# Query and key stacks of the score product moved from split F32R to scaled split FP16, with measured units, a scaled maxima row and a spread stacking schedule

A Trainium2 kernel in raw Bass, reviewed for correctness before it was run.

## The reference

~~~python
import numpy as np
import jax
import jax.numpy as jnp
def _softmax(x, axis=-1):
    return jax.nn.softmax(x, axis=axis)
def _gelu(x):
    return jax.nn.gelu(x, approximate=True)
def _silu(x):
    return jax.nn.silu(x)
def _sigmoid(x):
    return jax.nn.sigmoid(x)
def _layernorm(x, axis=-1, eps=1e-05):
    m = jnp.mean(x, axis=axis, keepdims=True)
    v = jnp.var(x, axis=axis, keepdims=True)
    return (x - m) / jnp.sqrt(v + eps)
def _scatter_add(tgt, idx, src, axis=0):
    return tgt.at[idx].add(src)
def _segment_sum(src, seg, n):
    return jax.ops.segment_sum(src, seg, n)
kernel_name = 'mk_macaron_d1_jaxref_r8_b58ce0'
def setup_inputs(seed: int=0):
    np.random.seed(seed)
    _w = jnp.asarray
    def _L0_attn_setup():
        import jax, jax.numpy as jnp
        import numpy as np
        D_MODEL, N_HEADS, N_KV, HEAD_DIM, D_LAT = (128, 8, 2, 128, 32)
        N_REP = N_HEADS // N_KV
        B, T = (2, 256)
        key = jax.random.key(seed)
        ks = jax.random.split(key, 8)
        s = lambda fan_in: 1.0 / np.sqrt(fan_in)
        return {'x': jax.random.normal(ks[0], (B, T, D_MODEL), jnp.float32), 'wq': jax.random.normal(ks[1], (D_MODEL, N_HEADS * HEAD_DIM), jnp.float32) * s(D_MODEL), 'wk_down': jax.random.normal(ks[2], (D_MODEL, N_KV * D_LAT), jnp.float32) * s(D_MODEL), 'wv_down': jax.random.normal(ks[3], (D_MODEL, N_KV * D_LAT), jnp.float32) * s(D_MODEL), 'wk_up': jax.random.normal(ks[4], (D_LAT, HEAD_DIM), jnp.float32) * s(D_LAT), 'wv_up': jax.random.normal(ks[5], (D_LAT, HEAD_DIM), jnp.float32) * s(D_LAT), 'wo': jax.random.normal(ks[6], (N_HEADS * HEAD_DIM, D_MODEL), jnp.float32) * s(N_HEADS * HEAD_DIM)}
    _L0_attn_in = _L0_attn_setup()
    def _L0_ffn_setup():
        import jax, jax.numpy as jnp
        import numpy as np
        TOP_K = 2
        EPS = 1e-10
        key = jax.random.key(seed)
        k1, k2, k3, k4 = jax.random.split(key, 4)
        B, S, H, E = (4, 256, 128, 8)
        tokens = jax.random.normal(k1, (B, S, H), dtype=jnp.float32)
        router_w = jax.random.normal(k2, (E, H), dtype=jnp.float32) * (1.0 / np.sqrt(H))
        router_b = jax.random.normal(k3, (E,), dtype=jnp.float32) * 0.01
        expert_weights = jax.random.normal(k4, (E, H, H), dtype=jnp.float32) * (1.0 / np.sqrt(H))
        return {'tokens': tokens, 'router_w': router_w, 'router_b': router_b, 'expert_weights': expert_weights}
    _L0_ffn_in = _L0_ffn_setup()
    _d = {'L0_attn_x': _L0_attn_in['x'], 'L0_attn_wq': _L0_attn_in['wq'], 'L0_attn_wk_down': _L0_attn_in['wk_down'], 'L0_attn_wv_down': _L0_attn_in['wv_down'], 'L0_attn_wk_up': _L0_attn_in['wk_up'], 'L0_attn_wv_up': _L0_attn_in['wv_up'], 'L0_attn_wo': _L0_attn_in['wo'], 'L0_ffn_router_w': _L0_ffn_in['router_w'], 'L0_ffn_router_b': _L0_ffn_in['router_b'], 'L0_ffn_expert_weights': _L0_ffn_in['expert_weights']}
    _x0 = _d['L0_attn_x']
    _d['L0_attn_x'] = jax.random.normal(jax.random.fold_in(jax.random.key(seed), 1), (4, 1024, 128), dtype=_x0.dtype)
    del _x0
    return _d
def reference(L0_attn_x, L0_attn_wq, L0_attn_wk_down, L0_attn_wv_down, L0_attn_wk_up, L0_attn_wv_up, L0_attn_wo, L0_ffn_router_w, L0_ffn_router_b, L0_ffn_expert_weights):
    def _L0_attn_ref(x, wq, wk_down, wv_down, wk_up, wv_up, wo):
        import jax, jax.numpy as jnp
        import numpy as np
        D_MODEL, N_HEADS, N_KV, HEAD_DIM, D_LAT = (128, 8, 2, 128, 32)
        N_REP = N_HEADS // N_KV
        B, T = (2, 256)
        Bq, Tq, _ = x.shape
        scale = HEAD_DIM ** (-0.5)
        q = (x @ wq).reshape(Bq, Tq, N_KV, N_REP, HEAD_DIM)
        k_lat = (x @ wk_down).reshape(Bq, Tq, N_KV, D_LAT)
        v_lat = (x @ wv_down).reshape(Bq, Tq, N_KV, D_LAT)
        k = jnp.einsum('bkhl,ld->bkhd', k_lat, wk_up)
        v = jnp.einsum('bkhl,ld->bkhd', v_lat, wv_up)
        scores = jnp.einsum('bqhrd,bkhd->bhrqk', q, k) * scale
        causal = jnp.tril(jnp.ones((Tq, Tq), dtype=bool))
        scores = jnp.where(causal, scores, jnp.finfo(scores.dtype).min)
        probs = jax.nn.softmax(scores, axis=-1)
        y = jnp.einsum('bhrqk,bkhd->bqhrd', probs, v)
        y = y.reshape(Bq, Tq, N_HEADS * HEAD_DIM)
        return y @ wo
    def _L0_ffn_ref(tokens, router_w, router_b, expert_weights):
        import jax, jax.numpy as jnp
        import numpy as np
        TOP_K = 2
        EPS = 1e-10
        B, S, H = tokens.shape
        E = expert_weights.shape[0]
        logits = jnp.einsum('bsh,eh->bse', tokens, router_w) + router_b
        probs = jax.nn.softmax(logits, axis=-1)
        top_p, top_i = jax.lax.top_k(probs, TOP_K)
        w = top_p / (jnp.sum(top_p, axis=-1, keepdims=True) + EPS)
        x = tokens.reshape(-1, H)
        idx = top_i.reshape(-1, TOP_K)
        wf = w.reshape(-1, TOP_K)
        y_all = jnp.einsum('nh,ehd->ned', x, expert_weights)
        y_k = jnp.take_along_axis(y_all, idx[:, :, None], axis=1)
        out = jnp.einsum('nk,nkh->nh', wf, y_k)
        acc = jnp.clip(jnp.sum(wf, axis=-1), EPS, None)
        out = (out / acc[:, None]).reshape(B, S, H)
        scale = 1.0 + jnp.sum(w, axis=-1, keepdims=True) * EPS
        return out * scale
    x = L0_attn_x
    x = x + 0.5 * _L0_ffn_ref(_layernorm(x, axis=-1), L0_ffn_router_w, L0_ffn_router_b, L0_ffn_expert_weights)
    x = x + _L0_attn_ref(_layernorm(x, axis=-1), L0_attn_wq, L0_attn_wk_down, L0_attn_wv_down, L0_attn_wk_up, L0_attn_wv_up, L0_attn_wo)
    x = x + 0.5 * _L0_ffn_ref(_layernorm(x, axis=-1), L0_ffn_router_w, L0_ffn_router_b, L0_ffn_expert_weights)
    return x
_drawn_inputs = setup_inputs
def setup_inputs(seed=0):
    import zlib
    import numpy as np
    out = dict(_drawn_inputs(seed))
    spreads = {}
    factors = {}
    for name, (base, spread) in spreads.items():
        noise = np.random.default_rng([zlib.crc32(name.encode()), seed]).standard_normal(out[name].shape)
        drawn = base * np.exp(spread * noise) if base else spread * noise
        out[name] = jnp.asarray(drawn.astype(out[name].dtype))
    for name, factor in factors.items():
        out[name] = (out[name] * factor).astype(out[name].dtype)
    return out
~~~

## The kernel before

This version passed the check below.

Parts that the change does not touch are left out, as marked.

~~~python
from collections import defaultdict, namedtuple
from contextlib import ExitStack
import concourse.bass as bass
from concourse import mybir
F32 = mybir.dt.float32
F32R = mybir.dt.float32r
BF16 = mybir.dt.bfloat16
ALU = mybir.AluOpType
ACT = mybir.ActivationFunctionType
AX = mybir.AxisListType
NB, T, D = 4, 1024, 128
P = 128
NT = T // P
CH = 512
NC = T // CH
TC = CH // P
NN = NB * NC
NE = 8
NH, NKV, DL = 8, 2, 32
NR = NH // NKV
SCALE = float(D) ** -0.5
LN_EPS = 1e-5
EPS = 1e-10
MASKED = -1e30
MROW = 3 * DL
KROWS = MROW + 2
QUADS = [(c, g) for c in range(NC) for g in range(NKV)]
NQ = len(QUADS)
QTILES = [TC * (c + 1) for c, g in QUADS]
QSTART = [NR * sum(QTILES[:q]) for q in range(NQ)]
NS = NR * sum(QTILES)
NG = sum(QTILES)
GSTART = [sum(QTILES[:q]) for q in range(NQ)]
NALL = NB * NS
NMX, NST, NFB = 2, 2, 2
MX, ST, OB, DB, FB = 0, 2, 4, 5, 6
NPG = 4
PV_LAG = 3
HALF = NE // 2
STAT_STEPS = 7
GATE_STEPS = 27
N_DMA = 16
CONST_STEPS = 9
Pace = namedtuple("Pace", "bn stats stat_slots power xn xt xt_step logits route route_slots y "
                          "bn_1 stats_1 power_1 xn_1 xt_1 key query query_step value")
QUICK = Pace(bn=0, stats=1, stat_slots=2, power=3, xn=4, xt=7, xt_step=0, logits=10, route=11, route_slots=4, y=16,
             bn_1=4, stats_1=14, power_1=16, xn_1=17, xt_1=20, key=23, query=24, query_step=1, value=27)
WIDE = Pace(bn=0, stats=3, stat_slots=2, power=6, xn=9, xt=14, xt_step=2, logits=20, route=23, route_slots=6, y=33,
            bn_1=4, stats_1=14, power_1=17, xn_1=19, xt_1=22, key=26, query=27, query_step=2, value=31)
PER_TILE = 3
Unit = namedtuple("Unit", "f index n count start pace")
FRONT = [Unit(0, 0, 0, 1, -70, QUICK), Unit(0, 1, 1, 1, -46, QUICK)] \
    + [Unit(0, b + 1, b * NC, NC, (b - 1) * NS - 11, WIDE) for b in range(1, NB)]
BACK = [Unit(1, b, b * NC, NC, (b + 1) * NS + (48 if b < NB - 2 else 14), WIDE) for b in range(NB - 1)] \
    + [Unit(1, NB - 1, NN - 2, 1, NALL - NS + 60, QUICK), Unit(1, NB, NN - 1, 1, NALL + 11, QUICK)]
UNITS = sorted(FRONT + BACK, key=lambda u: u.start + u.pace.y)
UNIT = {(u.f, u.n + i): u for u in UNITS for i in range(u.count)}
TILES = [(u.f, u.n + i, t) for u in UNITS for i in range(u.count) for t in range(TC)]
TILE = {k: i for i, k in enumerate(TILES)}
LO, HI = -72, NALL + 48
# ... lines 61 to 66 left out
PLAN = defaultdict(list)
for _u in UNITS:
# ... lines 69 to 74 left out
    for _i in range(_u.count):
# ... lines 76 to 93 left out
        if _u.f:
            PLAN["store", _y + TC * PER_TILE + 4].append(_n)
            continue
        PLAN["load", _y + TC * PER_TILE + 1].append(_n)
        PLAN["stats_1", _y + _p.stats_1].append(_n)
        PLAN["power_1", _y + _p.power_1].append(_n)
        for _h in range(2):
            PLAN["xn_1", _y + _p.xn_1 + _h].append((1, _n, _h))
        PLAN["xt_1", _y + _p.xt_1].append((1, _n))
        PLAN["xhi_1", _y + _p.xt_1 + 1].append((1, _n))
        PLAN["xlo_1", _y + _p.xt_1 + 2].append((1, _n))
        PLAN["key", _y + _p.key].append(_n)
        PLAN["key_parts", _y + _p.key + 1].append(_n)
        for _g in range(NKV):
            PLAN["query", _y + _p.query + _g * _p.query_step].append((_n, _g))
            PLAN["query_parts", _y + _p.query + _g * _p.query_step + 1].append((_n, _g))
        PLAN["value", _y + _p.value].append(_n)
        PLAN["value_copy", _y + _p.value + 1].append(_n)
for _n in range(NN):
    for _t in range(TC):
        PLAN["join", join_slot(_n) + _t].append((_n, _t))
    PLAN["joined", join_slot(_n) + TC].append(_n)
def quad_of(ls):
    return max(q for q in range(NQ) if QSTART[q] <= ls)
def score(n):
    b, ls = divmod(n, NS)
    q = quad_of(ls)
    j, r = divmod(ls - QSTART[q], NR)
    return b, q, j, r, max(0, j - TC * QUADS[q][0]) * P
def on_diagonal(q, j):
    return j >= TC * QUADS[q][0]
def group_end(b, q, j):
    return b * NS + QSTART[q] + NR * j + NR - 1
GROUPS = [(b, q, j) for b in range(NB) for q in range(NQ) for j in range(QTILES[q])]
GROUP = {g: i for i, g in enumerate(GROUPS)}
# ... lines 129 to 137 left out
MAXIMA = [(b, q) + m for b in range(NB) for q in range(NQ) for m in max_blocks(q)]
# ... lines 139 to 146 left out
MAX_AT = {}
# ... lines 148 to 154 left out
ROW_AT, END_AT, PV_AT = {}, {}, {}
# ... lines 156 to 160 left out
MX_USES, FB_HOME = [], {}
NOBODY = (None, LO)
FB_HELD = {FB + _i: NOBODY for _i in range(NFB)}
FB_EXTRA = {ST + _i: NOBODY for _i in range(NST)}
# ... lines 165 to 170 left out
for _s in range(LO, HI):
    if _s == 0:
        SCORES_AFTER = [FB_EXTRA[ST + _i][0] for _i in range(NST)]
        FB_EXTRA = {ST + _i: (("scores", NALL), NALL) for _i in range(NST)}
# ... lines 175 to 196 left out
MX_USE = {u: i for i, u in enumerate(MX_USES)}
# ... lines 198 to 200 left out
def macaron(nc, x, wq, wk_down, wv_down, wk_up, wv_up, wo, router_w, router_b, experts, out):
    ctx = ExitStack()
    with ctx:
        def sb(name, shape, dt=F32):
            return ctx.enter_context(nc.sbuf_tensor(name, shape, dt))
        def sem(name):
            return ctx.enter_context(nc.semaphore(name))
        def sems(name, n):
            return [sem(f"{name}{i}") for i in range(n)]
        bank = [ctx.enter_context(nc.psum_tensor(f"bank{i}", [P, CH], F32)) for i in range(8)]
        ident = sb("ident", [P, P])
        ident_b = sb("ident_b", [P, P], BF16)
        mask_qk = sb("mask_qk", [P, P], BF16)
        mask_kq = sb("mask_kq", [P, P], BF16)
        ones = sb("ones", [P, DL])
        rank = sb("rank", [P, NE])
        half_power = sb("half_power", [P, NT])
        rb_sb = sb("rb_sb", [P, NE])
        upT = sb("upT", [P, 2 * DL])
        aq_hi = sb("aq_hi", [P, NH * DL], F32R)
        aq_lo = sb("aq_lo", [P, NH * DL], F32R)
        down_hi = sb("down_hi", [P, 2 * NKV * DL], F32R)
        down_lo = sb("down_lo", [P, 2 * NKV * DL], F32R)
        we_hi = sb("we_hi", [P, NE * D], F32R)
        we_lo = sb("we_lo", [P, NE * D], F32R)
        rw_parts = sb("rw_parts", [P, 2 * NE], F32R)
        wo_lat = sb("wo_lat", [P, NKV, D])
        x0 = sb("x0", [P, NC, TC, D])
        x1 = sb("x1", [P, 2, NT, D])
        x2 = sb("x2", [P, 2 * NC, TC, D])
        prob = sb("prob", [P, NPG, NR, CH])
        den_t = sb("den_t", [P, CH])
        r_t = sb("r_t", [P, CH])
        wq_sb, wo_sb = (x2[:, i * NC:(i + 1) * NC].rearrange("p c t d -> p (c t) d") for i in range(2))
        wqT = x1[:, 1]
        wk_up_sb, wv_up_sb, rw_sb = den_t[0:DL, 0:D], den_t[0:DL, D:2 * D], den_t[0:NE, 2 * D:3 * D]
        down_sb = r_t[:, 0:2 * NKV * DL]
        we_sb = prob[:, 0].rearrange("p r q -> p (r q)")[:, 0:NE * D]
        stats = sb("stats", [P, 3, NN * TC, 6])
# ... lines 240 to 244 left out
        xn = sb("xn", [P, 4, TC, D])
        xT_hi = sb("xT_hi", [P, 4, CH], F32R)
        xT_lo = sb("xT_lo", [P, 4, CH], F32R)
        g_l = sb("g_l", [P, NT, NE])
        g_s = sb("g_s", [P, NT, NE])
        g_e = sb("g_e", [P, NT, NE])
        g_1 = sb("g_1", [P, NT, NE])
        g_r = sb("g_r", [P, 5, NT])
        gate = sb("gate", [P, 2, 2, NT, NE])
        scaled = sb("scaled", [P, 2, HALF, D])
        dve_sum = sb("dve_sum", [P, 2, 3, D])
        pair_sum = sb("pair_sum", [P, 2, 2, D])
        q_hi = sb("q_hi", [P, 2, NKV, CH], F32R)
        q_lo = sb("q_lo", [P, 2, NKV, CH], F32R)
        k_hi = sb("k_hi", [NKV * DL, 2, CH], F32R)
        k_lo = sb("k_lo", [NKV * DL, 2, CH], F32R)
        q_stack = sb("q_stack", [KROWS, NC, NH, CH], F32R)
        k_stack = sb("k_stack", [KROWS, 2, NKV, T], F32R)
        v_lat = sb("v_lat", [P, 2, NT, NKV, DL])
        m_part = sb("m_part", [P, 2, 2, NR, TC])
        m_fin = sb("m_fin", [P, 2, NR, TC])
        mT_hi = sb("mT_hi", [NR * TC, 2, P], F32R)
        mT_lo = sb("mT_lo", [NR * TC, 2, P], F32R)
        rec = sb("rec", [P, CH // DL])
        o_sb = sb("o_sb", [P, CH])
        yT = sb("yT", [P, NKV, T])
        small_loaded = sem("small_loaded")
        we_loaded = sem("we_loaded")
        rb_loaded = sem("rb_loaded")
        wq_loaded = sem("wq_loaded")
        wo_loaded = sem("wo_loaded")
        const_step = sem("const_step")
        set_up = sem("set_up")
        prep_pe = sem("prep_pe")
        prep_act = sem("prep_act")
        prep_dve = sem("prep_dve")
        x_loaded = sems("x_loaded", 2)
        bn_done = sems("bn_done", 3)
        stat_step = sems("stat_step", 3)
        rstd_step = sems("rstd_step", 3)
        xn_ready = sems("xn_ready", 3)
        xT_psum = sems("xT_psum", 3)
        xhi_ready = sems("xhi_ready", 3)
# ... lines 288 to 321 left out
        STACK_DMAS = 3 * (NR + 1)
        def cols(c):
            return slice(c * CH, (c + 1) * CH)
        def xt_home(l, n):
# ... lines 326 to 335 left out
        def route_bank(u):
# ... lines 337 to 341 left out
            return home[:, 0:nt * 2 * NE].rearrange("p (t e) -> p t e", t=nt), part, small
        def mx_bank(use):
            return bank[MX + MX_USE[use] % NMX]
        def fb_bank(use):
            return bank[FB_HOME[use][0]]
        def x_in(l, n):
# ... lines 348 to 357 left out
        def _(sp):
            def load(n):
                sp.dma_start(x0[:, n % 2], tokens(x, n)).then_inc(x_loaded[n % 2], N_DMA)
            load(0)
            sp.dma_start(rw_sb, router_w).then_inc(small_loaded, N_DMA)
            sp.dma_start(wk_up_sb, wk_up).then_inc(small_loaded, N_DMA)
            sp.dma_start(wv_up_sb, wv_up).then_inc(small_loaded, N_DMA)
            sp.dma_start(down_sb[:, 0:NKV * DL], wk_down).then_inc(small_loaded, N_DMA)
            sp.dma_start(down_sb[:, NKV * DL:], wv_down).then_inc(small_loaded, N_DMA)
            sp.dma_start(we_sb.rearrange("h (e d) -> h e d", e=NE),
                         experts.rearrange("e h d -> h e d")).then_inc(we_loaded, N_DMA)
            sp.dma_start(rb_sb[:], router_b.unsqueeze(0).to_broadcast([P, NE])).then_inc(rb_loaded, N_DMA)
            load(1)
            sp.dma_start(wq_sb, wq.rearrange("m (h d) -> m h d", h=NH)).then_inc(wq_loaded, N_DMA)
            sp.dma_start(wo_sb, wo.rearrange("(h d) n -> d h n", h=NH)).then_inc(wo_loaded, N_DMA)
            def stack_keys(n):
                b, c = divmod(n, NC)
                sp.wait_ge(klo_ready, n + 1)
                need(sp, st_done, (b - 1) * NS)
                for g in range(NKV):
                    rows = slice(g * DL, (g + 1) * DL)
                    for i, part in enumerate((k_hi, k_hi, k_lo)):
                        sp.dma_start(k_stack[i * DL:(i + 1) * DL, b % 2, g, cols(c)].bitcast(F32),
                                     part[rows, n % 2, :].bitcast(F32)).then_inc(stacked[c * NKV + g], N_DMA)
            def stack_queries(n, g, heads):
                b, c = divmod(n, NC)
                q = c * NKV + g
                sp.wait_ge(qlo_ready, n * NKV + g + 1)
                need(sp, st_done, (b - 1) * NS + QSTART[q] + NR * QTILES[q])
                for r in heads:
                    rows = slice(r * DL, (r + 1) * DL)
                    for i, part in enumerate((q_hi, q_lo, q_hi)):
                        sp.dma_start(q_stack[i * DL:(i + 1) * DL, c, g * NR + r, :].bitcast(F32),
                                     part[rows, n % 2, g, :].bitcast(F32)).then_inc(stacked[q], N_DMA)
            def stack_maxima(Q):
                c, g = QUADS[Q % NQ]
                sp.wait_ge(mlo_ready, Q + 1)
                for i, part in enumerate((mT_hi, mT_lo)):
                    sp.dma_start(q_stack[MROW + i:MROW + i + 1, c, g * NR:(g + 1) * NR, :].bitcast(F32),
                                 part[:, Q % 2, :].bitcast(F32)).then_inc(m_row[Q % NQ], N_DMA)
            for s in range(LO, HI):
                if s in ROW_AT:
                    stack_maxima(ROW_AT[s])
                for n in PLAN["key_parts", s - 1]:
                    stack_keys(n)
                for n, g in PLAN["query_parts", s - 1]:
                    stack_queries(n, g, range(NR) if n else range(NR // 2))
                for n in PLAN["load", s]:
                    if n + 2 < NN:
                        sp.wait_ge(dve_picked, (TILE[0, n, TC - 1] + 1) * HALF)
                        load(n + 2)
                for n in PLAN["store", s]:
                    sp.wait_ge(tile_done, TILE[1, n, TC - 1] + 1)
                    sp.dma_start(tokens(out, n), x2[:, n % 4]).then_inc(stored[n % 4], N_DMA)
            for i in range(4):
                sp.wait_ge(stored[i], NN // 4 * N_DMA)
        @block.gpsimd
        def _(pool):
# ... lines 416 to 455 left out
            def normalise(Q):
# ... lines 457 to 459 left out
                pool.wait_ge(den_step, 3 * Q + 3)
                need(pool, attn_done, b * NC + c - 1)
                nc.gpsimd.tensor_tensor(yT[:, g, cols(c)], o_sb[:], r_t[:], ALU.mult).then_inc(y_ready, 1)
            for s in range(LO, HI):
                if s - 2 in END_AT:
# ... lines 465 to 467 left out
                for n in PLAN["power_1", s]:
                    norm_power(1, n, 1)
                for f, n, t in PLAN["finish", s]:
                    finish_tile(f, n, t)
        @block.scalar
        def _(act):
            def copy(dst, src):
                return nc.scalar.activation(dst, src, ACT.Copy)
            def prepare_small():
                act.wait_ge(prep_pe, 1)
                copy(upT[:], bank[0][:, 0:2 * DL]).then_inc(prep_act, 1)
                copy(rw_parts[:, 0:NE], bank[0][:, 2 * DL:2 * DL + NE]).then_inc(prep_act, 1)
                copy(down_hi[:], down_sb).then_inc(prep_act, 1)
            def prepare_experts():
                act.wait_ge(we_loaded, N_DMA)
                copy(we_hi[:], we_sb).then_inc(prep_act, 1)
            def prepare_queries():
                for n in range(2):
                    act.wait_ge(prep_pe, 2 + n)
                    copy(wqT[:, n * TC:(n + 1) * TC, :].rearrange("p h d -> p (h d)"), bank[(MX + 1, DB)[n]][:])\
                        .then_inc(prep_act, 1)
            def prepare_rest():
                act.wait_ge(prep_pe, 4)
                copy(aq_hi[:], bank[OB][:, 0:NH * DL]).then_inc(prep_act, 1)
                act.wait_ge(prep_pe, 5)
                copy(wo_lat[:].rearrange("p g n -> p (g n)"), bank[MX + 1][:, 0:NKV * D]).then_inc(prep_act, 1)
            prepare_small()
            def standardise(l, n, half):
                if half == 0:
                    act.wait_ge(rstd_step[l], runs(l, n) * 2)
                    if l == 1:
                        act.wait_ge(xT_psum[0], n + 1)
                    else:
                        need(act, xT_psum[1 if l == 0 else 2], n - 1)
                for t in range(2 * half, 2 * half + 2):
                    at = n * TC + t
                    nc.scalar.activation(xn[:, xt_home(l, n), t, :], x_in(l, n)[:, t, :], ACT.Identity,
                                         bias=shift[:, l, at:at + 1],
                                         scale=rstd[:, l, at:at + 1]).then_inc(xn_ready[l], 1)
            def high_part(l, n):
                if l == 0:
                    need(act, v_done, n - 1)
                elif l == 1:
                    act.wait_ge(y_done, 2 * TILE[0, n, TC - 1] + 2)
                elif n >= 2:
                    act.wait_ge(y_done, 2 * TILE[1, n - 2, TC - 1] + 2)
                act.wait_ge(xT_psum[l], n + 1)
                copy(xT_hi[:, xt_home(l, n), :], fb_bank(("xt", l, n))[:]).then_inc(xhi_ready[l], 1)
            def gate_exponent(u):
                act.wait_ge(gate_step[u.f], u.index * GATE_STEPS + 4)
                nc.scalar.activation(g_e[:, 0:u.count * TC], g_s[:, 0:u.count * TC], ACT.Exp).then_inc(gate_exp[u.f], 1)
            def scale_tile(f, n, t):
                tile = TILE[f, n, t]
                if t == 0:
                    act.wait_ge(gate_step[f], routed(f, n))
                need(act, tile_done, tile - 1)
                act.wait_ge(y_done, 2 * tile + 1)
                for i in range(HALF):
                    nc.scalar.activation(scaled[:, tile % 2, i, :],
                                         fb_bank(("y", f, n, 2 * t))[:, i * D:(i + 1) * D], ACT.Copy,
                                         scale=gate_of(f, n, t)[:, i:i + 1]).then_inc(act_picked, 1)
            def keys(n):
                b, c = divmod(n, NC)
                for g in range(NKV):
                    need(act, stacked[c * NKV + g], b * STACK_DMAS * N_DMA)
                act.wait_ge(k_done, n + 1)
                copy(k_hi[:, n % 2, :], fb_bank(("k", n))[0:NKV * DL, :]).then_inc(khi_ready, 1)
            def queries(n, g):
                act.wait_ge(q_done, n * NKV + g + 1)
                copy(q_hi[:, n % 2, g, :], fb_bank(("q", n, g))[:]).then_inc(qhi_ready, 1)
            def stack_queries(g):
                act.wait_ge(qlo_ready, g + 1)
                for r in range(NR // 2, NR):
                    rows = slice(r * DL, (r + 1) * DL)
                    for i, part in enumerate((q_hi, q_lo, q_hi)):
                        act.dma_start(q_stack[i * DL:(i + 1) * DL, 0, g * NR + r, :].bitcast(F32),
                                      part[rows, 0, g, :].bitcast(F32)).then_inc(stacked[g], N_DMA)
            def values(n):
                b, c = divmod(n, NC)
                act.wait_ge(v_done, n + 1)
                need(act, pv_done, (b - 1) * NG)
                copy(v_lat[:, b % 2, c * TC:(c + 1) * TC].rearrange("p t g l -> p (t g l)"),
                     fb_bank(("v", n))[:, 0:TC * NKV * DL]).then_inc(v_ready, 1)
            def exponent(n):
                b, q, j, r, off = score(n)
                w = CH - off
                act.wait_ge(st_done, n + 1)
                k = GROUP[b, q, j]
                into = prob[:, k % NPG, r, 0:w]
                if r == 0:
                    need(act, pv_done, k - NPG + 1)
                nc.scalar.activation(into, bank[ST + n % NST][:, 0:w], ACT.Exp, scale=SCALE).then_inc(p_ready, 1)
            def maxima_high(Q):
                act.wait_ge(mT_psum, Q + 1)
                need(act, m_row[(Q - 2) % NQ], ((Q - 2) // NQ + 1) * 2 * N_DMA)
                copy(mT_hi[:, Q % 2, :], mx_bank(("row", Q))[0:NR * TC, 0:P]).then_inc(mhi_ready, 1)
            def output(Q):
                b, q = divmod(Q, NQ)
                act.wait_ge(pv_done, GROUP[b, q, QTILES[q] - 1] + 1)
                need(act, y_ready, Q)
                copy(o_sb[:], bank[OB][:]).then_inc(o_copied, 1)
            for s in range(LO, HI):
                if s in ROW_AT:
# ... lines 571 to 589 left out
                for u in PLAN["gate_exp", s]:
                    gate_exponent(u)
                    if u.start == FRONT[0].start:
                        prepare_queries()
                        prepare_rest()
                for f, n, t in PLAN["scale", s]:
                    scale_tile(f, n, t)
        @block.vector
        def _(dve):
            V = nc.vector
            for e in range(NE):
                V.memset(rank[:, e:e + 1], float(NE - e)).then_inc(set_up, 1)
            V.memset(ones[:], 1.0).then_inc(set_up, 1)
            V.memset(k_stack[MROW:KROWS, :, :, :].bitcast(F32), -1.0).then_inc(set_up, 1)
            def low(dst, src, hi):
                return V.tensor_tensor(dst, src, hi.bitcast(F32), ALU.subtract)
            def prepare_small():
                dve.wait_ge(prep_act, 2)
                low(rw_parts[:, NE:2 * NE], bank[0][:, 2 * DL:2 * DL + NE], rw_parts[:, 0:NE]).then_inc(prep_dve, 1)
                dve.wait_ge(prep_act, 3)
                low(down_lo[:], down_sb, down_hi[:]).then_inc(prep_dve, 1)
            def prepare_experts():
                dve.wait_ge(prep_act, 4)
                low(we_lo[:], we_sb, we_hi[:]).then_inc(prep_dve, 1)
                dve.wait_ge(rb_loaded, N_DMA)
                dve.wait_ge(set_up, NE + 2)
            def prepare_rest():
                dve.wait_ge(prep_act, 7)
                low(aq_lo[:], bank[OB][:, 0:NH * DL], aq_hi[:]).then_inc(prep_dve, 1)
            def halves(l, n, tiles):
                for t in tiles:
                    V.bn_stats(stats[:, l, n * TC + t, :], x_in(l, n)[:, t, :]).then_inc(bn_done[l], 1)
            def statistics(l, n, chunks, lo, hi):
                at, run = norm_tiles(l, n, chunks), runs(l, n)
                def step(i, op, *args, **kw):
                    if lo <= i < hi:
                        if i == 0:
                            dve.wait_ge(bn_done[l], (n + chunks) * TC)
                        else:
                            dve.wait_ge(stat_step[l], (run - 1) * STAT_STEPS + i)
                        op(*args, **kw).then_inc(stat_step[l], 1)
                mean_e, mean_o = (stats[:, l, at, i] for i in (1, 4))
                means, squares = (stats[:, l, at, i:i + 4:3] for i in (1, 2))
                nm, df, ve = neg_mean[:, l, at], diff[:, l, at], var_eps[:, l, at]
                step(0, V.reduce_sum, nm, means, AX.X)
                step(1, V.tensor_tensor, df, mean_e, mean_o, ALU.subtract)
                step(2, V.tensor_tensor, df, df, df, ALU.mult)
# ... lines 637 to 640 left out
            def low_part(l, n):
                home = xt_home(l, n)
                dve.wait_ge(xhi_ready[l], n + 1)
                low(xT_lo[:, home, :], fb_bank(("xt", l, n))[:], xT_hi[:, home, :]).then_inc(xlo_ready[l], 1)
            def routing(u, lo, hi):
                f, nt = u.f, u.count * TC
                def per_expert(ap):
# ... lines 648 to 694 left out
                step(26, 25, V.tensor_tensor, gate[:, f, u.index % 2, 0:nt], s_l, per_expert(p_7), ALU.mult)
            def combine(f, n, t):
                tile = TILE[f, n, t]
                if t == 0:
# ... lines 699 to 703 left out
                for e in range(HALF):
# ... lines 705 to 708 left out
                    V.scalar_tensor_tensor(out=sums[e % 3], in0=fb_bank(("y", f, n, 2 * t + 1))[:, e * D:(e + 1) * D],
                                           scalar=gate_of(f, n, t)[:, HALF + e:HALF + e + 1], in1=addends[e],
                                           op0=ALU.mult, op1=ALU.add).then_inc(dve_picked, 1)
            def chains(s, part):
                for u, i in PLAN["route", s]:
                    k, parts = i * 3 + part, u.pace.route_slots * 3
# ... lines 715 to 722 left out
            def reduce(m):
                b, q, i, r, k, w = MAXIMA[m]
                Q, c = b * NQ + q, QUADS[q][0]
                into = (m_part[:, Q % 2, k // CH] if c else m_fin[:, Q % 2])[:, r, i % TC:i % TC + 1]
                if m == quad_maxima(Q) - NR * QTILES[q]:
                    need(dve, mT_psum, Q - 1)
                dve.wait_ge(mx_done, m + 1)
                V.reduce_max(into, mx_bank(("block", m))[:, 0:w], AX.X).then_inc(mx_red, 1)
            def merge(Q):
                dve.wait_ge(mx_red, quad_maxima(Q))
                V.tensor_tensor(m_fin[:, Q % 2], m_part[:, Q % 2, 0], m_part[:, Q % 2, 1], ALU.max)\
                    .then_inc(m_merged, 1)
            def maxima_low(Q):
                dve.wait_ge(mhi_ready, Q + 1)
                low(mT_lo[:, Q % 2, :], mx_bank(("row", Q))[0:NR * TC, 0:P], mT_hi[:, Q % 2, :]).then_inc(mlo_ready, 1)
            def denominators(Q, step):
                if step == 0:
                    b, q = divmod(Q, NQ)
                    dve.wait_ge(pv_done, GROUP[b, q, QTILES[q] - 1] + 1)
                    V.transpose(den_t[:], bank[DB][:]).then_inc(den_step, 1)
                elif step == 1:
                    dve.wait_ge(den_step, 3 * Q + 1)
                    V.reciprocal(rec[:], den_t[:, 0:CH:DL]).then_inc(den_step, 1)
                else:
                    dve.wait_ge(den_step, 3 * Q + 2)
                    need(dve, y_ready, Q)
                    V.transpose(r_t[:].rearrange("p (n l) -> p n l", l=DL),
                                rec[:].unsqueeze(2).to_broadcast([P, CH // DL, DL])).then_inc(den_step, 1)
            def join(n):
                dve.wait_ge(attn_done, n + 1)
# ... lines 753 to 755 left out
            for s in range(LO, HI):
# ... lines 757 to 773 left out
                for l, n in PLAN["bn", s]:
                    if l == 0:
                        dve.wait_ge(x_loaded[n % 2], (n // 2 + 1) * N_DMA)
                    else:
                        dve.wait_ge(x2_ready, n + 1)
# ... lines 779 to 785 left out
                        prepare_experts()
                    low_part(l, n)
                if s - 1 in END_AT:
                    denominators(END_AT[s - 1], 2)
                for n in PLAN["key_parts", s]:
                    dve.wait_ge(khi_ready, n + 1)
                    low(k_lo[:, n % 2, :], fb_bank(("k", n))[0:NKV * DL, :], k_hi[:, n % 2, :]).then_inc(klo_ready, 1)
                for n, g in PLAN["query_parts", s]:
                    dve.wait_ge(qhi_ready, n * NKV + g + 1)
                    low(q_lo[:, n % 2, g, :], fb_bank(("q", n, g))[:], q_hi[:, n % 2, g, :]).then_inc(qlo_ready, 1)
                for f, n, t in PLAN["combine", s]:
                    if (f, n, t) == (0, 0, 0):
                        prepare_rest()
                    combine(f, n, t)
                chains(s, 2)
        @block.tensor
        def _(pe):
            mm = nc.tensor.matmul
            mx_taken = [0]
            def prepare_small():
                pe.wait_ge(const_step, CONST_STEPS)
                pe.wait_ge(small_loaded, 5 * N_DMA)
                nc.tensor.transpose(bank[0][:, 0:DL], wk_up_sb, ident[0:DL, 0:DL])
                nc.tensor.transpose(bank[0][:, DL:2 * DL], wv_up_sb, ident[0:DL, 0:DL])
                nc.tensor.transpose(bank[0][:, 2 * DL:2 * DL + NE], rw_sb, ident[0:NE, 0:NE])\
                    .then_inc(prep_pe, 1)
            def prepare_rest():
                pe.wait_ge(wq_loaded, N_DMA)
                for n in range(2):
                    for i in range(NH // 2):
                        last = nc.tensor.transpose(bank[(MX + 1, DB)[n]][:, i * P:(i + 1) * P], wq_sb[:, n * NH // 2 + i, :],
                                                   ident[:])
                    last.then_inc(prep_pe, 1)
                pe.wait_ge(prep_act, 6)
                for h in range(NH):
                    last = mm(bank[OB][:, h * DL:(h + 1) * DL], wqT[:, h, :], upT[:, 0:DL],
                              start=True, stop=True)
                last.then_inc(prep_pe, 1)
                pe.wait_ge(wo_loaded, N_DMA)
                for h in range(NH):
                    g, r = divmod(h, NR)
                    last = mm(bank[MX + 1][r * DL:(r + 1) * DL, g * D:(g + 1) * D], upT[:, DL:2 * DL], wo_sb[:, h, :],
                              start=True, stop=True)
                last.then_inc(prep_pe, 1)
            prepare_small()
            def take_mx(use):
                n = MX_USE[use]
                assert n == mx_taken[0]
                mx_taken[0] += 1
                if n >= NMX:
                    what, i = MX_USES[n - NMX]
                    if what == "block":
                        pe.wait_ge(mx_red, i + 1)
                    else:
                        pe.wait_ge(mlo_ready, i + 1)
                return mx_bank(use)
            def release(use):
                if use is None:
                    return
                what, *of = use
                if what == "scores":
                    pe.wait_ge(p_ready, of[0])
                elif what == "join":
                    pe.wait_ge(x2_ready, of[0] + 1)
# ... lines 850 to 853 left out
                elif what == "y":
                    f, m, j = of
                    pe.wait_ge(dve_picked if j % 2 else act_picked, (TILE[f, m, j // 2] + 1) * HALF)
                elif what == "k":
                    pe.wait_ge(klo_ready, of[0] + 1)
                elif what == "q":
                    pe.wait_ge(qlo_ready, of[0] * NKV + of[1] + 1)
                else:
                    pe.wait_ge(v_ready, of[0] + 1)
            def take_fb(use):
                release(FB_HOME[use][1])
                return fb_bank(use)
            def three(dst, lhs, rhs):
                mm(dst, lhs[0], rhs[0], start=True, stop=False)
                mm(dst, lhs[0], rhs[1], start=False, stop=False)
                return mm(dst, lhs[1], rhs[0], start=False, stop=True)
            def both(hi, lo, *at):
                return hi[at], lo[at]
            def x_part(l, n, lo=0, hi=CH):
                return both(xT_hi, xT_lo, slice(None), xt_home(l, n), slice(lo, hi))
            def transposes(l, n):
# ... lines 875 to 893 left out
            def expert_products(f, n, j):
# ... lines 895 to 897 left out
                three(take_fb(("y", f, n, j))[:], x_part(2 * f, n, t * P, (t + 1) * P),
                      both(we_hi, we_lo, slice(None), cols(half))).then_inc(y_done, 1)
            nk = NKV * DL
            def key_projection(n):
# ... lines 902 to 905 left out
                pe.wait_ge(xlo_ready[1], n + 1)
                three(into[0:nk, :], (down_hi[:, 0:nk], down_lo[:, 0:nk]), x_part(1, n)).then_inc(k_done, 1)
            def query_projection(n, g):
                three(take_fb(("q", n, g))[:], both(aq_hi, aq_lo, slice(None), slice(g * P, (g + 1) * P)),
# ... lines 910 to 916 left out
            def maxima_row(Q):
                into = take_mx(("row", Q))
                if QUADS[Q % NQ][0]:
                    pe.wait_ge(m_merged, (Q // NQ) * NKV + Q % NKV + 1)
                else:
                    pe.wait_ge(mx_red, quad_maxima(Q))
                nc.tensor.transpose(into[0:NR * TC, 0:P], m_fin[:, Q % 2].rearrange("p r i -> p (r i)"), ident[:])\
                    .then_inc(mT_psum, 1)
            def maximum(m):
# ... lines 926 to 929 left out
                if m == quad_maxima(b * NQ + q) - NR * QTILES[q]:
                    pe.wait_ge(stacked[q], (b + 1) * STACK_DMAS * N_DMA)
                last = mm(into[:, 0:w], q_stack[0:MROW, c, g * NR + r, (i % TC) * P:(i % TC + 1) * P],
                          k_stack[0:MROW, b % 2, g, k:k + w], start=True, stop=not diagonal)
# ... lines 934 to 936 left out
            def scores(n):
                b, q, j, r, off = score(n)
                c, g = QUADS[q]
                if j == 0 and r == 0:
                    pe.wait_ge(m_row[q], (b + 1) * 2 * N_DMA)
                if n < NST:
                    release(SCORES_AFTER[n])
                else:
                    pe.wait_ge(p_ready, n - NST + 1)
                into = bank[ST + n % NST]
                last = mm(into[:, 0:CH - off], k_stack[:, b % 2, g, j * P:(j + 1) * P],
# ... lines 948 to 951 left out
            def weighted_values(b, q, j):
# ... lines 953 to 956 left out
                if first:
                    need(pe, o_copied, b * NQ + q)
                    need(pe, den_step, (b * NQ + q - 1) * 3 + 1)
                    pe.wait_ge(v_ready, b * NC + c + 1)
                pe.wait_ge(p_ready, group_end(b, q, j) + 1)
                for r in range(NR):
                    mm(bank[OB][r * DL:(r + 1) * DL, off:CH], v_lat[:, b % 2, j, g, :], weights[:, r, 0:CH - off],
# ... lines 964 to 968 left out
            def join(n, i):
                b, c = divmod(n, NC)
                into = fb_bank(("join", n)) if i else take_fb(("join", n))
                if i == 0:
                    pe.wait_ge(y_ready, b * NQ + (c + 1) * NKV)
                t = c * TC + i
                for g in range(NKV):
# ... lines 976 to 979 left out
            for s in range(LO, HI):
# ... lines 981 to 990 left out
                for l, n in PLAN["xt_1", s]:
                    transposes(l, n)
                for n in PLAN["key", s]:
                    key_projection(n)
                for n, g in PLAN["query", s]:
# ... lines 996 to 999 left out
                    transposes(l, n)
                for f, n in PLAN["logits", s]:
                    router(f, n)
                    if (f, n) == (0, 0):
                        prepare_rest()
                for f, n, j in PLAN["y", s]:
                    expert_products(f, n, j)
_INS = ["L0_attn_x", "L0_attn_wq", "L0_attn_wk_down", "L0_attn_wv_down", "L0_attn_wk_up", "L0_attn_wv_up",
        "L0_attn_wo", "L0_ffn_router_w", "L0_ffn_router_b", "L0_ffn_expert_weights"]
def kernel(**inputs):
    import numpy as np
    import concourse.bacc as bacc
    from concourse.bass_utils import run_bass_kernel_spmd
    nc = bacc.Bacc("TRN2", target_bir_lowering=False, num_devices=1)
    arrays, args = {}, []
    for name in _INS:
        a = np.ascontiguousarray(inputs[name])
        arrays[f"in_{name}"] = a
        args.append(nc.dram_tensor(f"in_{name}", a.shape, mybir.dt.from_np(a.dtype), kind="ExternalInput").ap())
    out = nc.dram_tensor("out_x", (NB, T, D), F32, kind="ExternalOutput").ap()
# ... lines 1020 to 1023 left out
~~~

## The change

The score and maxima matmuls now read FP16 high and low parts instead of F32R ones, which halves the bytes of `q_stack`, `k_stack` and the stacking DMAs. To stay in FP16 range, queries and keys are divided by the largest absolute entries of the folded query matrix and of the key down-projection. Those units are computed on the chip during set-up and restored through `exp_scale` in the exponential. The maxima row is carried in units of 64, and the stacking DMAs on the sync queue are spread over more slots, per group and per head.

~~~diff
--- before.py
+++ after.py
@@ -4,8 +4,9 @@
 from concourse import mybir
 F32 = mybir.dt.float32
 F32R = mybir.dt.float32r
 BF16 = mybir.dt.bfloat16
+FP16 = mybir.dt.float16
 ALU = mybir.AluOpType
 ACT = mybir.ActivationFunctionType
 AX = mybir.AxisListType
 NB, T, D = 4, 1024, 128
@@ -23,8 +24,10 @@
 EPS = 1e-10
 MASKED = -1e30
 MROW = 3 * DL
 KROWS = MROW + 2
+MUNIT = 64.0
+TINY = 1e-30
 QUADS = [(c, g) for c in range(NC) for g in range(NKV)]
 NQ = len(QUADS)
 QTILES = [TC * (c + 1) for c, g in QUADS]
 QSTART = [NR * sum(QTILES[:q]) for q in range(NQ)]
@@ -106,8 +109,12 @@
         PLAN["key_parts", _y + _p.key + 1].append(_n)
         for _g in range(NKV):
             PLAN["query", _y + _p.query + _g * _p.query_step].append((_n, _g))
             PLAN["query_parts", _y + _p.query + _g * _p.query_step + 1].append((_n, _g))
+            _k = _y + _p.key + 2 + 6 * _g
+            PLAN["stack_keys", _k].append((_n, _g))
+            for _r in range(NR):
+                PLAN["stack_queries", _k + 1 + _r].append((_n, _g, _r))
         PLAN["value", _y + _p.value].append(_n)
         PLAN["value_copy", _y + _p.value + 1].append(_n)
 for _n in range(NN):
     for _t in range(TC):
@@ -212,8 +219,9 @@
         ident_b = sb("ident_b", [P, P], BF16)
         mask_qk = sb("mask_qk", [P, P], BF16)
         mask_kq = sb("mask_kq", [P, P], BF16)
         ones = sb("ones", [P, DL])
+        ones_row = sb("ones_row", [2, P])
         rank = sb("rank", [P, NE])
         half_power = sb("half_power", [P, NT])
         rb_sb = sb("rb_sb", [P, NE])
         upT = sb("upT", [P, 2 * DL])
@@ -224,8 +232,13 @@
         we_hi = sb("we_hi", [P, NE * D], F32R)
         we_lo = sb("we_lo", [P, NE * D], F32R)
         rw_parts = sb("rw_parts", [P, 2 * NE], F32R)
         wo_lat = sb("wo_lat", [P, NKV, D])
+        peak = sb("peak", [P, 2])
+        peaks = sb("peaks", [2, 4])
+        unit = sb("unit", [P, 2])
+        per_unit = sb("per_unit", [P, 2])
+        exp_scale = sb("exp_scale", [P, 1])
         x0 = sb("x0", [P, NC, TC, D])
         x1 = sb("x1", [P, 2, NT, D])
         x2 = sb("x2", [P, 2 * NC, TC, D])
         prob = sb("prob", [P, NPG, NR, CH])
@@ -253,19 +266,19 @@
         gate = sb("gate", [P, 2, 2, NT, NE])
         scaled = sb("scaled", [P, 2, HALF, D])
         dve_sum = sb("dve_sum", [P, 2, 3, D])
         pair_sum = sb("pair_sum", [P, 2, 2, D])
-        q_hi = sb("q_hi", [P, 2, NKV, CH], F32R)
-        q_lo = sb("q_lo", [P, 2, NKV, CH], F32R)
-        k_hi = sb("k_hi", [NKV * DL, 2, CH], F32R)
-        k_lo = sb("k_lo", [NKV * DL, 2, CH], F32R)
-        q_stack = sb("q_stack", [KROWS, NC, NH, CH], F32R)
-        k_stack = sb("k_stack", [KROWS, 2, NKV, T], F32R)
+        q_hi = sb("q_hi", [P, 2, NKV, CH], FP16)
+        q_lo = sb("q_lo", [P, 2, NKV, CH], FP16)
+        k_hi = sb("k_hi", [NKV * DL, 2, CH], FP16)
+        k_lo = sb("k_lo", [NKV * DL, 2, CH], FP16)
+        q_stack = sb("q_stack", [KROWS, NC, NH, CH], FP16)
+        k_stack = sb("k_stack", [KROWS, 2, NKV, T], FP16)
         v_lat = sb("v_lat", [P, 2, NT, NKV, DL])
         m_part = sb("m_part", [P, 2, 2, NR, TC])
         m_fin = sb("m_fin", [P, 2, NR, TC])
-        mT_hi = sb("mT_hi", [NR * TC, 2, P], F32R)
-        mT_lo = sb("mT_lo", [NR * TC, 2, P], F32R)
+        mT_hi = sb("mT_hi", [NR * TC, 2, P], FP16)
+        mT_lo = sb("mT_lo", [NR * TC, 2, P], FP16)
         rec = sb("rec", [P, CH // DL])
         o_sb = sb("o_sb", [P, CH])
         yT = sb("yT", [P, NKV, T])
         small_loaded = sem("small_loaded")
@@ -277,8 +290,10 @@
         set_up = sem("set_up")
         prep_pe = sem("prep_pe")
         prep_act = sem("prep_act")
         prep_dve = sem("prep_dve")
+        peak_step = sem("peak_step")
+        peak_pe = sem("peak_pe")
         x_loaded = sems("x_loaded", 2)
         bn_done = sems("bn_done", 3)
         stat_step = sems("stat_step", 3)
         rstd_step = sems("rstd_step", 3)
@@ -369,40 +384,39 @@
             sp.dma_start(rb_sb[:], router_b.unsqueeze(0).to_broadcast([P, NE])).then_inc(rb_loaded, N_DMA)
             load(1)
             sp.dma_start(wq_sb, wq.rearrange("m (h d) -> m h d", h=NH)).then_inc(wq_loaded, N_DMA)
             sp.dma_start(wo_sb, wo.rearrange("(h d) n -> d h n", h=NH)).then_inc(wo_loaded, N_DMA)
-            def stack_keys(n):
+            def stack_keys(n, g):
                 b, c = divmod(n, NC)
                 sp.wait_ge(klo_ready, n + 1)
                 need(sp, st_done, (b - 1) * NS)
-                for g in range(NKV):
-                    rows = slice(g * DL, (g + 1) * DL)
-                    for i, part in enumerate((k_hi, k_hi, k_lo)):
-                        sp.dma_start(k_stack[i * DL:(i + 1) * DL, b % 2, g, cols(c)].bitcast(F32),
-                                     part[rows, n % 2, :].bitcast(F32)).then_inc(stacked[c * NKV + g], N_DMA)
-            def stack_queries(n, g, heads):
+                rows = slice(g * DL, (g + 1) * DL)
+                for i, part in enumerate((k_hi, k_hi, k_lo)):
+                    sp.dma_start(k_stack[i * DL:(i + 1) * DL, b % 2, g, cols(c)],
+                                 part[rows, n % 2, :]).then_inc(stacked[c * NKV + g], N_DMA)
+            def stack_queries(n, g, r):
                 b, c = divmod(n, NC)
                 q = c * NKV + g
                 sp.wait_ge(qlo_ready, n * NKV + g + 1)
                 need(sp, st_done, (b - 1) * NS + QSTART[q] + NR * QTILES[q])
-                for r in heads:
-                    rows = slice(r * DL, (r + 1) * DL)
-                    for i, part in enumerate((q_hi, q_lo, q_hi)):
-                        sp.dma_start(q_stack[i * DL:(i + 1) * DL, c, g * NR + r, :].bitcast(F32),
-                                     part[rows, n % 2, g, :].bitcast(F32)).then_inc(stacked[q], N_DMA)
+                rows = slice(r * DL, (r + 1) * DL)
+                for i, part in enumerate((q_hi, q_lo, q_hi)):
+                    sp.dma_start(q_stack[i * DL:(i + 1) * DL, c, g * NR + r, :],
+                                 part[rows, n % 2, g, :]).then_inc(stacked[q], N_DMA)
             def stack_maxima(Q):
                 c, g = QUADS[Q % NQ]
                 sp.wait_ge(mlo_ready, Q + 1)
                 for i, part in enumerate((mT_hi, mT_lo)):
-                    sp.dma_start(q_stack[MROW + i:MROW + i + 1, c, g * NR:(g + 1) * NR, :].bitcast(F32),
-                                 part[:, Q % 2, :].bitcast(F32)).then_inc(m_row[Q % NQ], N_DMA)
+                    sp.dma_start(q_stack[MROW + i:MROW + i + 1, c, g * NR:(g + 1) * NR, :],
+                                 part[:, Q % 2, :]).then_inc(m_row[Q % NQ], N_DMA)
             for s in range(LO, HI):
                 if s in ROW_AT:
                     stack_maxima(ROW_AT[s])
-                for n in PLAN["key_parts", s - 1]:
-                    stack_keys(n)
-                for n, g in PLAN["query_parts", s - 1]:
-                    stack_queries(n, g, range(NR) if n else range(NR // 2))
+                for n, g in PLAN["stack_keys", s]:
+                    stack_keys(n, g)
+                for n, g, r in PLAN["stack_queries", s]:
+                    if n or r < NR // 2:
+                        stack_queries(n, g, r)
                 for n in PLAN["load", s]:
                     if n + 2 < NN:
                         sp.wait_ge(dve_picked, (TILE[0, n, TC - 1] + 1) * HALF)
                         load(n + 2)
@@ -470,10 +484,10 @@
                 for f, n, t in PLAN["finish", s]:
                     finish_tile(f, n, t)
         @block.scalar
         def _(act):
-            def copy(dst, src):
-                return nc.scalar.activation(dst, src, ACT.Copy)
+            def copy(dst, src, scale=1.0):
+                return nc.scalar.activation(dst, src, ACT.Copy, scale=scale)
             def prepare_small():
                 act.wait_ge(prep_pe, 1)
                 copy(upT[:], bank[0][:, 0:2 * DL]).then_inc(prep_act, 1)
                 copy(rw_parts[:, 0:NE], bank[0][:, 2 * DL:2 * DL + NE]).then_inc(prep_act, 1)
@@ -530,19 +544,22 @@
                 b, c = divmod(n, NC)
                 for g in range(NKV):
                     need(act, stacked[c * NKV + g], b * STACK_DMAS * N_DMA)
                 act.wait_ge(k_done, n + 1)
-                copy(k_hi[:, n % 2, :], fb_bank(("k", n))[0:NKV * DL, :]).then_inc(khi_ready, 1)
+                if n == 0:
+                    act.wait_ge(peak_step, 7)
+                copy(k_hi[:, n % 2, :], fb_bank(("k", n))[0:NKV * DL, :], per_unit[0:NKV * DL, 1:2])\
+                    .then_inc(khi_ready, 1)
             def queries(n, g):
                 act.wait_ge(q_done, n * NKV + g + 1)
-                copy(q_hi[:, n % 2, g, :], fb_bank(("q", n, g))[:]).then_inc(qhi_ready, 1)
+                copy(q_hi[:, n % 2, g, :], fb_bank(("q", n, g))[:], per_unit[:, 0:1]).then_inc(qhi_ready, 1)
             def stack_queries(g):
                 act.wait_ge(qlo_ready, g + 1)
                 for r in range(NR // 2, NR):
                     rows = slice(r * DL, (r + 1) * DL)
                     for i, part in enumerate((q_hi, q_lo, q_hi)):
-                        act.dma_start(q_stack[i * DL:(i + 1) * DL, 0, g * NR + r, :].bitcast(F32),
-                                      part[rows, 0, g, :].bitcast(F32)).then_inc(stacked[g], N_DMA)
+                        act.dma_start(q_stack[i * DL:(i + 1) * DL, 0, g * NR + r, :],
+                                      part[rows, 0, g, :]).then_inc(stacked[g], N_DMA)
             def values(n):
                 b, c = divmod(n, NC)
                 act.wait_ge(v_done, n + 1)
                 need(act, pv_done, (b - 1) * NG)
@@ -555,13 +572,14 @@
                 k = GROUP[b, q, j]
                 into = prob[:, k % NPG, r, 0:w]
                 if r == 0:
                     need(act, pv_done, k - NPG + 1)
-                nc.scalar.activation(into, bank[ST + n % NST][:, 0:w], ACT.Exp, scale=SCALE).then_inc(p_ready, 1)
+                nc.scalar.activation(into, bank[ST + n % NST][:, 0:w], ACT.Exp,
+                                     scale=exp_scale[:, 0:1]).then_inc(p_ready, 1)
             def maxima_high(Q):
                 act.wait_ge(mT_psum, Q + 1)
                 need(act, m_row[(Q - 2) % NQ], ((Q - 2) // NQ + 1) * 2 * N_DMA)
-                copy(mT_hi[:, Q % 2, :], mx_bank(("row", Q))[0:NR * TC, 0:P]).then_inc(mhi_ready, 1)
+                copy(mT_hi[:, Q % 2, :], mx_bank(("row", Q))[0:NR * TC, 0:P], 1.0 / MUNIT).then_inc(mhi_ready, 1)
             def output(Q):
                 b, q = divmod(Q, NQ)
                 act.wait_ge(pv_done, GROUP[b, q, QTILES[q] - 1] + 1)
                 need(act, y_ready, Q)
@@ -599,11 +617,14 @@
             V = nc.vector
             for e in range(NE):
                 V.memset(rank[:, e:e + 1], float(NE - e)).then_inc(set_up, 1)
             V.memset(ones[:], 1.0).then_inc(set_up, 1)
-            V.memset(k_stack[MROW:KROWS, :, :, :].bitcast(F32), -1.0).then_inc(set_up, 1)
+            V.memset(ones_row[:], 1.0).then_inc(set_up, 1)
+            V.memset(k_stack[MROW:KROWS, :, :, :], -MUNIT).then_inc(set_up, 1)
             def low(dst, src, hi):
                 return V.tensor_tensor(dst, src, hi.bitcast(F32), ALU.subtract)
+            def scaled_low(dst, src, scale, hi):
+                return V.scalar_tensor_tensor(out=dst, in0=src, scalar=scale, in1=hi, op0=ALU.mult, op1=ALU.subtract)
             def prepare_small():
                 dve.wait_ge(prep_act, 2)
                 low(rw_parts[:, NE:2 * NE], bank[0][:, 2 * DL:2 * DL + NE], rw_parts[:, 0:NE]).then_inc(prep_dve, 1)
                 dve.wait_ge(prep_act, 3)
@@ -611,12 +632,27 @@
             def prepare_experts():
                 dve.wait_ge(prep_act, 4)
                 low(we_lo[:], we_sb, we_hi[:]).then_inc(prep_dve, 1)
                 dve.wait_ge(rb_loaded, N_DMA)
-                dve.wait_ge(set_up, NE + 2)
+                dve.wait_ge(set_up, NE + 3)
             def prepare_rest():
                 dve.wait_ge(prep_act, 7)
+                V.tensor_reduce(out=peak[:, 0:1], in_=bank[OB][:, 0:NH * DL], op=ALU.max, axis=AX.X,
+                                apply_absolute_value=True).then_inc(peak_step, 1)
+                V.tensor_reduce(out=peak[:, 1:2], in_=down_sb[:, 0:NKV * DL], op=ALU.max, axis=AX.X,
+                                apply_absolute_value=True).then_inc(peak_step, 1)
                 low(aq_lo[:], bank[OB][:, 0:NH * DL], aq_hi[:]).then_inc(prep_dve, 1)
+            def prepare_units():
+                dve.wait_ge(peak_pe, 1)
+                V.reduce_max(peaks[:, 0:1], bank[MX][0:2, 0:P], AX.X).then_inc(peak_step, 1)
+                dve.wait_ge(peak_step, 3)
+                V.tensor_scalar(peaks[:, 2:4], ident[0:2, 0:2], peaks[:, 0:1], TINY, ALU.mult, ALU.max)\
+                    .then_inc(peak_step, 1)
+                dve.wait_ge(peak_pe, 2)
+                V.tensor_copy(unit[:], bank[MX][:, 0:2]).then_inc(peak_step, 1)
+                dve.wait_ge(peak_step, 5)
+                V.reciprocal(per_unit[:], unit[:]).then_inc(peak_step, 1)
+                V.tensor_scalar(exp_scale[:], unit[:, 0:1], unit[:, 1:2], SCALE, ALU.mult, ALU.mult).then_inc(peak_step, 1)
             def halves(l, n, tiles):
                 for t in tiles:
                     V.bn_stats(stats[:, l, n * TC + t, :], x_in(l, n)[:, t, :]).then_inc(bn_done[l], 1)
             def statistics(l, n, chunks, lo, hi):
@@ -733,9 +769,10 @@
                 V.tensor_tensor(m_fin[:, Q % 2], m_part[:, Q % 2, 0], m_part[:, Q % 2, 1], ALU.max)\
                     .then_inc(m_merged, 1)
             def maxima_low(Q):
                 dve.wait_ge(mhi_ready, Q + 1)
-                low(mT_lo[:, Q % 2, :], mx_bank(("row", Q))[0:NR * TC, 0:P], mT_hi[:, Q % 2, :]).then_inc(mlo_ready, 1)
+                scaled_low(mT_lo[:, Q % 2, :], mx_bank(("row", Q))[0:NR * TC, 0:P], 1.0 / MUNIT, mT_hi[:, Q % 2, :])\
+                    .then_inc(mlo_ready, 1)
             def denominators(Q, step):
                 if step == 0:
                     b, q = divmod(Q, NQ)
                     dve.wait_ge(pv_done, GROUP[b, q, QTILES[q] - 1] + 1)
@@ -788,16 +825,21 @@
                 if s - 1 in END_AT:
                     denominators(END_AT[s - 1], 2)
                 for n in PLAN["key_parts", s]:
                     dve.wait_ge(khi_ready, n + 1)
-                    low(k_lo[:, n % 2, :], fb_bank(("k", n))[0:NKV * DL, :], k_hi[:, n % 2, :]).then_inc(klo_ready, 1)
+                    scaled_low(k_lo[:, n % 2, :], fb_bank(("k", n))[0:NKV * DL, :], per_unit[0:NKV * DL, 1:2],
+                               k_hi[:, n % 2, :]).then_inc(klo_ready, 1)
                 for n, g in PLAN["query_parts", s]:
                     dve.wait_ge(qhi_ready, n * NKV + g + 1)
-                    low(q_lo[:, n % 2, g, :], fb_bank(("q", n, g))[:], q_hi[:, n % 2, g, :]).then_inc(qlo_ready, 1)
+                    scaled_low(q_lo[:, n % 2, g, :], fb_bank(("q", n, g))[:], per_unit[:, 0:1],
+                               q_hi[:, n % 2, g, :]).then_inc(qlo_ready, 1)
                 for f, n, t in PLAN["combine", s]:
                     if (f, n, t) == (0, 0, 0):
+                        prepare_units()
+                    combine(f, n, t)
+                for u, i in PLAN["route", s]:
+                    if u.n == 0 and u.f == 0 and i == 2:
                         prepare_rest()
-                    combine(f, n, t)
                 chains(s, 2)
         @block.tensor
         def _(pe):
             mm = nc.tensor.matmul
@@ -826,8 +868,13 @@
                     g, r = divmod(h, NR)
                     last = mm(bank[MX + 1][r * DL:(r + 1) * DL, g * D:(g + 1) * D], upT[:, DL:2 * DL], wo_sb[:, h, :],
                               start=True, stop=True)
                 last.then_inc(prep_pe, 1)
+            def prepare_units():
+                pe.wait_ge(peak_step, 2)
+                nc.tensor.transpose(bank[MX][0:2, 0:P], peak[:], ident[:]).then_inc(peak_pe, 1)
+                pe.wait_ge(peak_step, 4)
+                mm(bank[MX][:, 0:2], ones_row[:], peaks[:, 2:4], start=True, stop=True).then_inc(peak_pe, 1)
             prepare_small()
             def take_mx(use):
                 n = MX_USE[use]
                 assert n == mx_taken[0]
@@ -1002,8 +1049,10 @@
                     router(f, n)
                     if (f, n) == (0, 0):
                         prepare_rest()
                 for f, n, j in PLAN["y", s]:
+                    if (f, n, j) == (0, 0, 0):
+                        prepare_units()
                     expert_products(f, n, j)
 _INS = ["L0_attn_x", "L0_attn_wq", "L0_attn_wk_down", "L0_attn_wv_down", "L0_attn_wk_up", "L0_attn_wv_up",
         "L0_attn_wo", "L0_ffn_router_w", "L0_ffn_router_b", "L0_ffn_expert_weights"]
 def kernel(**inputs):
~~~

## The check

The check is the build for the chip, then a run in the instruction-level simulator with its race detector on. The run must end, and the outputs must be finite and agree with the reference within bounds. The ways it can end:

A. it passes
B. a data race: two accesses to the same memory (SBUF, PSUM or DRAM) that nothing orders, a PSUM bank conflict among them
C. a semaphore race: a wait that different increments can meet, or an increment or clear that is not ordered with a wait and can change what the wait sees
D. deadlock or hang: instructions wait on each other for ever, whether the build finds the cycle, the simulator stops, or the run times out
E. NaN or inf turns up in an output or on the way
F. wrong values: finite, but they differ from the reference by more than the check allows
G. a read of memory that was never written or still holds another tile's data, or an access out of bounds
H. the build refuses the kernel: no space, an operand or instruction that the hardware rules do not allow, or a check of the builder such as low-precision accumulation
I. the chip stops the program with an error

## The review, before the run

**Unit chain.** `peak_step` is incremented only by the Vector engine: two `tensor_reduce` (1, 2), `reduce_max` (3), `tensor_scalar` (4), `tensor_copy` (5), `reciprocal` (6), `exp_scale` (7). PE waits for 2 and 4, Vector for 3 and 5, ScalarE for 7 in `keys(0)`. `peak_pe` goes 1, 2 and Vector waits for both. The counts agree.

**Can the chain stall?** Vector's `prepare_rest` now runs at route step `i == 2` of the first unit and waits for `prep_act` 7. That count comes from ScalarE after `gate_exponent`, which needs gate step 4. With 27 steps over 12 parts, step 4 falls in route slot 0, so it is already past. PE then blocks before the first `expert_products` until Vector reaches `prepare_units`. That call comes before `combine(0,0,0)` waits for any expert product, so there is no cycle.

**Bank 0 (`bank[MX]`).** Its earlier readers, `upT` and both `rw_parts` copies, precede `peak_step` 2 through `prep_act` 7 and Vector's order. The unit matmul follows the `reduce_max` read (wait for 4). The first `maximum` takes the bank with no `take_mx` wait. However, it waits for `stacked[0]`, which follows `klo_ready`, `khi_ready` and `peak_step` 7, so the `unit` read is finished.

**Visibility of `per_unit`.** Vector reads it in `scaled_low` with no wait of its own on step 6. `khi_ready` comes from ScalarE after `act.wait_ge(peak_step, 7)`, so the order is transitive. `exp_scale` is covered by the same wait. `ident` reaches Vector through `const_step`, PE and ScalarE. `down_sb` aliases `r_t`, which is first overwritten in `denominators`, after Vector has passed `dve.wait_ge(peak_step, 3)`.

**`set_up`.** There are 8 + 1 + 1 + 1 = 11 memsets, and the wait is `NE + 3`.

**Unit matmul.** `ident * peak max TINY` gives diag(pq, pk) with 1e-30 off the diagonal. Multiplying by `ones_row` broadcasts [pq, pk] to all partitions, with no zero divide. `peaks[:, 1]` is never read.

**`stacked` counts.** Each (n, g) gets 3 key DMAs and 4 × 3 query DMAs, which is 15 = `STACK_DMAS`. For n = 0 the sync queue does r < 2 and ScalarE does r = 2, 3. Part buffers are reused only after `keys(n)` sees the previous batch's full count for both groups. The `need(sp, st_done, ...)` guards on both stacks are kept.

**Numerics.** After normalisation |q'| and |k'| are at most 128, so a score is at most 32·128·128 = 524288. Divided by 64 that is 8192, inside FP16. The memset of -64 restores the product. Two FP16 parts carry about 22 bits, and `exp_scale` = pq·pk·SCALE undoes the units. Rounding of the maximum cancels between numerator and denominator. The -1e30 mask still gives exp = 0.

**Operands.** FP16 is written to SBUF only, so the 4-byte rule for PSUM writes (Trainium skill, "PSUM — Partial Sum Buffer") is not touched. `scalar_tensor_tensor` has one PSUM input and matching start partitions. A pointer scale on `ACT.Copy` was already used in `scale_tile`. The `mT` DMA moves 16 × 128 into 4 × 512 elements in the same order. The keyword `apply_absolute_value` is taken on trust.

**Least trusted place: the spread stacking schedule on the in-order sync queue.** `stack_maxima(Q)` could sit ahead of stack DMAs that PE needs before it reaches that row. Reading `_y` as start + y + 12·i, a wide unit stacks quad 0 at 50–54 within the batch window, quad 1 at 56–60, quad 2 at 62–66 and quad 3 at 68–72. Previously the last of these was 65.

Quad 3's row of the running batch is due by slot 64, so it is probably placed in the high fifties. The next batch's first maxima come at about the same time, after 54. For batch 0, quad 1 finishes on the sync queue by −21 and quad 3 by 5, well before their maxima.

A deadlock would need that row at or before slot 54 with next-batch maxima already ahead of it on PE. The omitted `MAX_AT` lines could only just allow that. The wait of quad 3's queries on `st_done` existed before and now starts later.

Chances: A 75%, B 4%, C 2%, D 8%, E 1%, F 4%, G 1%, H 4%, I 1%.

Forecast: A

## The result

The version passed the check. It also gave the right result on a Trainium2 chip.

## Which parts matter

Each of these was run through the same check:

- the change without its part at lines 737 to 1006 (from `low(mT_lo[:, Q % 2, :], mx_bank(("row", Q))[0:NR * TC, 0:P], mT_hi[:, `) of the kernel before: was refused by the build ("AssertionError: tensor_tensor free size mismatch: AP[0] has 512 elements per partition, AP[2] has 256 elements per partition /   line 1056, in kernel: macaron(nc, *args, out) /   line 615, in macaron: @block.vector")

## Why

The check and a Trainium2 run both came out right, so the whole change holds for the inputs run. The run with a part left out settles one place. The rest is read from the printed code.

**FP16 low parts.** The helper `low` reads its third operand as `hi.bitcast(F32)`, which suits F32R parts of four bytes. On a 512-element FP16 part the bitcast leaves 256 elements. With the part from line 737 on left out, the build refused with "AP[0] has 512 elements per partition, AP[2] has 256 elements per partition". A maxima part has only 128 elements, so the message must come from a key or query part. `scaled_low` passes `hi` without a bitcast and applies the same scale as the ScalarE copy, so high and low parts are in one unit.

**Unit chain.** Vector alone raises `peak_step`: two absolute maxima (1, 2), `reduce_max` (3), the diagonal (4), `tensor_copy` (5), `reciprocal` (6), `exp_scale` (7). Each dependent step has a wait: `dve.wait_ge(peak_step, 3)` before `peaks[:, 0:1]` is used as a scalar and `dve.wait_ge(peak_step, 5)` before `unit` is read. The Trainium skill, "VectorE: DVE Perf Modes", says program order alone does not make such a read safe. `act.wait_ge(peak_step, 7)` in `keys(0)` covers `per_unit` and `exp_scale` on ScalarE, and through `khi_ready` also covers `per_unit` in `scaled_low`. A wait for 6 would by itself have covered `per_unit` but not `exp_scale` (not run).

**Place of the chain in the streams.** PE runs `prepare_units()` before `expert_products(0, 0, 0)`. Vector runs its own `prepare_units()` before `combine(0, 0, 0)`, and `prepare_rest()` runs earlier, in the routing slots. PE therefore waits for Vector work that comes ahead of Vector's need for the expert products. Had Vector called it after that `combine`, PE would have held back the products which `combine` consumes, and neither could have moved (not run).

**Bank 0 and set-up.** The unit matmul overwrites `bank[MX]` only after `pe.wait_ge(peak_step, 4)`, so `reduce_max` has read the transpose. The first `maximum` waits for `stacked[0]`, which follows `peak_step` 7. The extra memset makes 11 increments, matched by `dve.wait_ge(set_up, NE + 3)`. Vector passes that before raising `peak_step`, so PE's read of `ones_row` is ordered too.

**Stack counts.** Each quad receives 3 key and 12 query DMAs per batch, equal to `STACK_DMAS = 3 * (NR + 1)`. For n = 0 the test `if n or r < NR // 2` leaves heads 2 and 3 to ScalarE. A dropped or doubled head would change the count that `stacked` reaches, against the fixed count that PE waits for (not run).

**Spread schedule.** With `_y` read as in the review, for batch 1 the sync queue stacks quad 3 at slots 68 to 72, and its queries wait for `st_done` 96. Quad 3's row of batch 0 is needed by score 64. If slot s issues score s, which the left-out lines of the PE loop would have to confirm, it must stand at or before slot 64 on the sync queue, ahead of that block. The opposite case, a row standing before stacking work that PE needs first, depends on `MAX_AT` and `ROW_AT` lines not printed. The passing run excludes it for this schedule.

**Numerics.** A normalised row has absolute sum at most 128, so scaled q and k stay within 128 and scores within 524288. Dividing by `MUNIT` gives at most 8192, which FP16 holds. The memset of `-MUNIT` restores the product, and `exp_scale` restores both units. A memset left at -1.0 would have subtracted a sixty-fourth of the maximum (not run). Rounding of the maximum is common to numerator and denominator.

The evidence does not settle how near the error came to the bound, whether these inputs need `MUNIT`, or how much slack the sync queue has. The left-out run stopped at build, so it tests neither the unit chain nor the schedule.

## On a chip

The Trainium skill, "DMA: Bandwidth & Descriptors", says an intermediate semaphore count does not tell which bytes have landed. By the code, consumers of the stacks wait for a batch's full count on `stacked`, and `keys` waits for the previous batch's full count before the parts are rewritten. The chip run shown gave the right result; how the timing of further runs might vary is not shown.

## The review in hindsight

The forecast was right. The deciding steps were the `peak_step` count from 1 to 7 against every wait, the position of both `prepare_units` calls ahead of the expert products, and the full count of 15 DMAs per quad. The bound of 524288, and 8192 after division, closed the FP16 range question.

The 8% for a deadlock went to the sync queue's order. Half of that could have been closed under the review's own reading of the slots: quad 3's row is due by slot 64, while the first wait for `st_done` 96 stands at slot 69, so the row is not behind it. The other half, the row against the next batch's first maxima, depends on lines left out, and the review said so.

One gap: the review did not compare `low` with `scaled_low`. The run with a part left out shows that the `bitcast(F32)` in `low` no longer fits FP16 parts. Checking that every call on a retyped buffer had been replaced would have belonged under operands.

## What to carry to other kernels

When buffers change to a narrower dtype, check every helper that reinterprets them: a bitcast that kept the element count at four bytes halves it at two, and here the build refused the version in which the old helper stayed. When a new cross-engine set-up chain is inserted into running streams, compare its place on each engine with what the other engine needs next, and count its semaphore step by step. When DMAs are spread over later slots of an in-order queue, recount the increments per consumer and place each blocking wait against the work queued behind it.
